# A change to a kernel

A Trainium2 kernel in raw Bass. Each change is traced through the code before it is run; then its result is given, and at the end why.

## The inputs

From the reference program:

~~~python
kernel_name = 'mk_metaformer_d1_conv_nchw512_r4_4e329b'
~~~

The reference program's inputs, by name, type and shape:

~~~text
x: float32 [4, 128, 32, 32]
L0_conv_w_scale1: float32 [32, 128, 1, 1]
L0_conv_gn1_g: float32 [32]
L0_conv_gn1_b: float32 [32]
L0_conv_w_cata: float32 [9, 32, 3, 3]
L0_conv_w_catb: float32 [9, 32, 3, 3]
L0_conv_w_catc: float32 [9, 32, 3, 3]
L0_conv_w_catd: float32 [9, 32, 3, 3]
L0_conv_w_scale2: float32 [32, 160, 1, 1]
L0_conv_gn2_g: float32 [32]
L0_conv_gn2_b: float32 [32]
L0_conv_w_scale3: float32 [128, 32, 1, 1]
L0_conv_gn3_g: float32 [128]
L0_conv_gn3_b: float32 [128]
L0_ffn_gate_w: float32 [8, 128]
L0_ffn_w1: float32 [8, 512, 128]
L0_ffn_b1: float32 [8, 512]
L0_ffn_w2: float32 [8, 128, 512]
L0_ffn_b2: float32 [8, 128]
~~~

## The kernel

This version passes the check below. Parts that the changes do not touch are left out, as marked.

~~~python
from contextlib import ExitStack
import concourse.bass as bass
import numpy as np
from concourse import mybir
from concourse.alu_op_type import AluOpType as ALU
ACT = mybir.ActivationFunctionType
F32 = mybir.dt.float32
F16 = mybir.dt.float16
I32 = mybir.dt.int32
U32 = mybir.dt.uint32
AX_X = mybir.AxisListType.X
P = 128
B, C, HH, WW = 4, 128, 32, 32
HW = HH * WW
T = B * HW
CI = 32
KK = 9
DILS = (1, 4, 8, 12)
ND = len(DILS)
PAD = max(DILS)
WP = HH + 2 * PAD
HALF = HW // 2
RH = HH // 2
PT = HW // P
TT = T // P
E, HID = 8, 512
HC = HID // P
NQ = 2 * TT
STEP = 2 * P
NJ = (2 * T + E * (STEP - 1)) // STEP
LN_C_EPS, GN_EPS, LN_T_EPS = 1e-6, 1e-5, 1e-5
SX = 2.0 ** 7
SW = 2.0 ** 8
SF = 2.0 ** 12
COLS = {}
def _cols():
    at = 0
    for name, n in (("gn", 6), ("w1", CI), ("gate", E), ("wcat", KK * ND * KK), ("w2", 5 * CI),
                    ("w3", C), ("ident", P), ("avg", P), ("group", P), ("fold", 4 * KK), ("iota8", E),
                    ("count", NJ), ("row", 1)):
        COLS[name] = (at, at + n)
        at += n
    return at
NS = _cols()
WX = {"w1": (0, HID), "w2": (HID, 2 * HID), "b1": (2 * HID, 2 * HID + HC), "b2": (2 * HID + HC, 2 * HID + HC + 1)}
NWX = WX["b2"][1]
# ... lines 47 to 49 left out
def shape_constants():
    c32 = np.zeros((P, NS - COLS["ident"][0]), np.float32)
    base = COLS["ident"][0]
    def put(name, value, rows=P):
        a, b = COLS[name]
        c32[:rows, a - base:b - base] = value
# ... lines 56 to 64 left out
    put("count", np.arange(1, NJ + 1))
    put("row", np.arange(P)[:, None])
    c16 = np.zeros((P, NC16), np.float16)
    c16[:, 0:P] = np.eye(P)
# ... lines 69 to 77 left out
def build(nc, x, small, c16, experts, out):
    ctx = ExitStack()
    with ctx:
        def sb(name, shape, dt=F32):
            return ctx.enter_context(nc.sbuf_tensor(name, shape, dt))
        def sem(name):
            return ctx.enter_context(nc.semaphore(name))
        X = sb("X", [P, T])
        prm = sb("prm", [P, NS])
        k16 = sb("k16", [P, NC16], F16)
        SCR = sb("SCR", [P, 2 * TT * C + STEP])
        RG = sb("RG", [P, P + E])
        WC1 = sb("WC1", [P, CI])
        WCS = sb("WCS", [P, 2, KK * ND * KK], F16)
        WCB = sb("WCB", [P, KK, ND, P // 2], F16)
        W2B = sb("W2B", [P, 5, P])
        W3Z = sb("W3Z", [P, B, P])
        MV = sb("MV", [P, 4, HW])
        MSQ, VAR, LOG = MV[:, 0, :], MV[:, 1, :], MV[:, 2:4, :]
        Z = sb("Z", [P, HW])
        RX = sb("RX", [P, 2 * WP * WP])
        XD = RX[:, 0:WP * WP].rearrange("p (h w) -> p h w", w=WP)
        XP = [RX[:, (2 + i) * WP * WP // 2:(3 + i) * WP * WP // 2].bitcast(F16).rearrange("p (h w) -> p h w", w=WP)
              for i in range(2)]
        HI = [slice(0, P // 2), slice(P // 2, P)]
        LO = HI[::-1]
        XTL = RX[:, 0:TT * (C + E)].rearrange("p (t n) -> p t n", t=TT)
        st = sb("st", [P, 2, 6])
        aff = sb("aff", [P, 16])
        FE = sb("FE", [P, 2, PT * B * KK])
        mx = sb("mx", [P, ND, PT * B])
        FHL = sb("FHL", [P, ND, PT * B * KK, 2], F16)
        FT = sb("FT", [P, ND, HW], F16)
        PRF = sb("PRF", [P, 8 * HW + STEP])
        PR = PRF[:, 0:8 * HW].rearrange("p (a n) -> p a n", a=8)
        DIRECT = MV[:, 0:2, :]
        SUM1, SUM2, RING, OWN = PR[:, 0:2, :], PR[:, 2:4, :], PR[:, 4:7, :], PR[:, 7, :]
        R3 = PR[:, 0:4, :]
        NROW = C
        XN = SCR[:, TT * C:TT * C + TT * NROW].rearrange("p (t n) -> p t n", n=NROW)
        XSQ = PR[:, 0:T // HW, :].rearrange("p a n -> p (a n)")
        Y2 = Z
        Y3_BANK = (0, 2, 6, 0)
        TOKEN_BANK = (5, 2, 3)
        OHN, RUN = 16, 4
        NRUN = OHN // RUN
        OHR = SCR[:, 0:TT * C].bitcast(F16).rearrange("p (m i r n) -> p m i r n", i=NRUN, r=P, n=RUN)
        OHQ = PR[:, :, :].rearrange("p a n -> p (a n)")[:, 0:3 * TT * NQ].bitcast(F16).rearrange(
            "p (m v i q n) -> p m v i q n", v=3, i=NRUN, q=NQ, n=RUN)
        WIDE = RX[:, TT * (C + E):2 * WP * WP].bitcast(F16)
        IOTA_R = WIDE[:, 0:P * RUN].rearrange("p (r n) -> p r n", n=RUN)
        YIN = SCR[:, 0:2 * TT * C].rearrange("p (j t c) -> p j t c", j=2, c=C)
        CMB = PR[:, 0:2, :].rearrange("p s (i n) -> p s i n", n=C)
        OUT = PR[:, 2:4, :]
# ... lines 132 to 150 left out
        dsti = sb("dsti", [P, 3, NQ], I32)
        gates = sb("gates", [P, 2, TT])
        NR = 8
        NWE = 4
        GX = RX[:, 0:NR * C].rearrange("p (r n) -> p r n", r=NR)
        YS = RX[:, NR * C:2 * NR * C].rearrange("p (r n) -> p r n", r=NR)
        WE = RX[:, 2 * NR * C:2 * NR * C + NWE * NWX].rearrange("p (s n) -> p s n", s=NWE)
        XTA, YTA = SCR, PRF
        GF = MV[:, 2:4, :]
        GY = MV[:, 0, :].rearrange("p (s n) -> p s n", n=C)
        PS = ctx.enter_context(nc.psum_tensor("PS", [P, 8, 512], F32))
        xr = nc.dram_tensor("token_rows", [T, NROW], F32).ap()
        yr = nc.dram_tensor("expert_rows", [2 * T, C], F32).ap()
        def prm_(name):
            a, b = COLS[name]
            return prm[:, a:b]
        def k16_(name):
            a, b = C16[name]
            return k16[:, a:b]
        def bank(i, n=512):
            return PS[:, i, 0:n]
        def banks2(i):
            return PS[:, i:i + 2, :].rearrange("p a n -> p (a n)")
        def tap_view(t, d, k, r0=0, rows=HH):
            oy, ox = PAD + d * (k // 3 - 1) + r0, PAD + d * (k % 3 - 1)
            return t[:, oy:oy + rows, ox:ox + WW]
        def plane(v):
            return v.rearrange("p (h w) -> p h w", w=WW)
        small_in, c16_in = sem("small_in"), sem("c16_in")
        w_in = [sem(f"w_in{w}") for w in range(4)]
        x_in = [sem(f"x_in{b}") for b in range(B)]
        wmean_done = sem("wmean_done")
        wc_ready = sem("wc_ready")
        wcb_ready, w2b_ready, w3z_ready = sem("wcb_ready"), sem("w2b_ready"), sem("w3z_ready")
        zero_done = sem("zero_done")
        xsq_done = sem("xsq_done")
        mean_done, u_done, msq_done = sem("mean_done"), sem("u_done"), sem("msq_done")
        mean2_done, var_done, std_done = sem("mean2_done"), sem("var_done"), sem("std_done")
        gvar_done, gstd_done, gaff_done = sem("gvar_done"), sem("gstd_done"), sem("gaff_done")
        xd_done, xh_done, xl_done = sem("xd_done"), sem("xh_done"), sem("xl_done")
        logit_done, log_done, tlog_done = sem("logit_done"), sem("log_done"), sem("tlog_done")
        fsub_done, fexp_done, fhl_done = sem("fsub_done"), sem("fexp_done"), sem("fhl_done")
        fmax_done, fsum_done, frec_done, fn_done, fhi_done = (sem(n) for n in (
            "fmax_done", "fsum_done", "frec_done", "fn_done", "fhi_done"))
        ft_done, ftc_done = sem("ft_done"), sem("ftc_done")
        fb_done, prod_done, acc_done = sem("fb_done"), sem("prod_done"), sem("acc_done")
        ring_used, own_used = sem("ring_used"), sem("own_used")
        oh_done, ohp_done, wide_done, gscale_done = sem("oh_done"), sem("ohp_done"), sem("wide_done"), sem("gscale_done")
        ln_done = sem("ln_done")
        gn2v_done, gn2s_done, gn2a_done, y2_done = sem("gn2v_done"), sem("gn2s_done"), sem("gn2a_done"), sem("y2_done")
        y3_done, gs_done, gm_done = sem("y3_done"), sem("gs_done"), sem("gm_done")
        gn3v_done, gn3s_done, gn3a_done = sem("gn3v_done"), sem("gn3s_done"), sem("gn3a_done")
        r3_done, x1_done = sem("r3_done"), [sem(f"x1_done{b}") for b in range(B)]
        tok_done, tokc_done = sem("tok_done"), sem("tokc_done")
        tstat_done, tvar_done, tstd_done, taff_done = sem("tstat_done"), sem("tvar_done"), sem("tstd_done"), sem("taff_done")
        xn_done, rows_out = sem("xn_done"), [sem(f"rows_out{b}") for b in range(B)]
        gsub_done, gexp_done = sem("gsub_done"), sem("gexp_done")
        mask_done, rank_done = sem("mask_done"), sem("rank_done")
        scatter_ready = sem("scatter_ready")
        zeros_done, si_done = sem("zeros_done"), sem("si_done")
        qr_done, ohr_done, ohq_done = sem("qr_done"), sem("ohr_done"), sem("ohq_done")
        dest_done, steps_done, pad_done = sem("dest_done"), sem("steps_done"), sem("pad_done")
        gather_ready = sem("gather_ready")
        g_in = [sem(f"g_in{j}") for j in range(8)]
        y_out = [sem(f"y_out{j}") for j in range(8)]
        xt_done, xtc_done, h_done, gelu_done = sem("xt_done"), sem("xtc_done"), sem("h_done"), sem("gelu_done")
        y_done, yt_done, to_done, ys_done = sem("y_done"), sem("yt_done"), sem("to_done"), sem("ys_done")
        y_in = [sem(f"y_in{i}") for i in range(2 * B)]
        comb_done, ot_done, fin_done = sem("comb_done"), sem("ot_done"), sem("fin_done")
        gates_done, gated_done = sem("gates_done"), sem("gated_done")
        dve_step, pool_step = sem("dve_step"), sem("pool_step")
        out_done = [sem(f"out_done{b}") for b in range(B)]
        pool_held = sem("pool_held")
        PLAN = ('SsDssEsss', 'SsDssEsss', 'SsDssEsss', 'SPsPsDsPE')
        NPR = ND * KK
        def of_kind(kinds, n):
            return sum(1 for m in range(n) if PLAN[m // KK][m % KK] in kinds)
        FB_BANK = (2, 3, 4)
        def product_buffer(n):
            d, kind = n // KK, PLAN[n // KK][n % KK]
            return {"S": SUM2[:, d % 2, :], "D": SUM1[:, d % 2, :], "E": OWN, "s": RING[:, of_kind("s", n) % 3, :],
                    "P": DIRECT[:, of_kind("P", n) % 2, :]}[kind]
        TOP = 3
        SOFTMAX_STEPS = (0, 1, 2, 3, 4, 6)
        FILTERS_AT = 2 * TOP + 8
        LOGITS_AT = (8, 9, 9, 10, 11, 12, 12, 13, 14)
        FIRST_FILTERS_AFTER = 5
        ACCUMULATE = []
        for n in range(NPR):
            d, kind = n // KK, PLAN[n // KK][n % KK]
            for h in range(2):
                if kind == "E":
                    ACCUMULATE.append((2 * n + 7 + h, d, "D", h))
                if kind == "P":
                    ACCUMULATE.append((2 * n + 3 + h, d, n, h))
                if n % KK == KK - 1:
                    ACCUMULATE.append((2 * n + h + (14 if d < ND - 1 else 4), d, "S", h))
        ACCUMULATE.sort(key=lambda a: a[0])
        def accumulated(d, what):
            return 2 + [a[1:] for a in ACCUMULATE].index((d, what, 1))
        NPAIR = NQ // 2
        OLAG = 1
        SCATTERS_FROM = 14
        def complete(m):
            if m >= NJ:
                return 2 * T
            return STEP * m - max(min((STEP - 1) * f, STEP * m - 2 * T // E * f) for f in range(E))
        LAST_WRITE = [min(m for m in range(NJ + 1) if complete(m) >= STEP * (k + 1)) for k in range(NPAIR)]
        def turned_out_by(j):
            begun = (j + 3) // 2 if j < NPAIR - 3 else NPAIR // 2 + 3 * (j - NPAIR + 4) // 2
            return min(begun, sum(1 for m in LAST_WRITE if m <= j - OLAG))
        def turned_by(j):
            return min(NPAIR, j + 3 if j >= 0 else 1)
        def part(j, name):
            a, b = WX[name]
            return WE[:, j % NWE, a:b]
        def first_layer(j, c):
            at = (c % 2) * STEP
            return PS[:, 2 + 2 * (j % 2) + c // 2, at:at + STEP]
        IN, OUT_T = PS[:, 0, 0:STEP], PS[:, 1, 0:STEP]
        def second_layer(j):
            return PS[:, 6 + j % 2, 0:STEP]
        def column(engine, j):
            return nc.values_load(ati[0:1, 1, j:j + 1], engines=(engine,), min_val=0, max_val=2 * T - 1,
                                  skip_runtime_bounds_check_because="a step begins at a slot of its expert")
        def load_outputs(engine, b, h):
            t0 = b * PT + h * PT // 2
            engine.dma_start(YIN[:, :, t0:t0 + PT // 2, :].rearrange("p c t n -> p c (t n)"),
                             yr.rearrange("(p c t) n -> p c (t n)", c=2, t=TT)[:, :, t0 * C:(t0 + PT // 2) * C]
                             ).then_inc(y_in[2 * b + h], 16)
        block = ctx.enter_context(nc.Block())
        @block.sync
        def _(sp):
            sp.dma_start(prm[:, :], small).then_inc(small_in, 16)
            for b in (1, 3):
                sp.dma_start(X[:, b * HW:(b + 1) * HW], x[b]).then_inc(x_in[b], 16)
            for b in range(B):
                sp.wait_ge(xn_done, PT * (b + 1))
                sp.dma_start(xr[b * HW:(b + 1) * HW, :].rearrange("(i p) n -> p i n", p=P),
                             XN[:, b * PT:(b + 1) * PT, :]).then_inc(rows_out[b], 16)
            sp.wait_ge(steps_done, 2)
            for j in range(NJ):
                if j >= NWE:
                    sp.wait_ge(yt_done, j - NWE + 1)
                e = nc.values_load(ati[0:1, 0, j:j + 1], engines=(mybir.EngineType.SP,), min_val=0, max_val=E - 1,
                                   skip_runtime_bounds_check_because="a minimum with E - 1 bounds it")
                sp.dma_start(WE[:, j % NWE, :], experts[:, bass.ds(e, 1), :].rearrange("p e n -> p (e n)")
                             ).then_inc(w_in[j % NWE], 16)
            for j in range(NR):
                sp.wait_ge(y_out[j], 16 * ((NQ - 1 - j) // NR + 1))
            for b in range(B):
                load_outputs(sp, b, 0)
            for b in range(B):
                for h in range(2):
                    sp.wait_ge(fin_done, 2 * b + h + 1)
                    sp.dma_start(out[b][:, h * HALF:(h + 1) * HALF],
                                 OUT[:, b % 2, h * HALF:(h + 1) * HALF]).then_inc(out_done[b], 16)
            for b in range(B):
                sp.wait_ge(out_done[b], 32)
        @block.gpsimd
        def _(pool):
            for t in (XD, XP[0], XP[1], WCB, W2B, W3Z):
                ap = t[:, :, :] if len(t.shape) == 3 else t[:, :, :, :].rearrange("p a b c -> p a (b c)")
                nc.gpsimd.memset(ap, 0.0).then_inc(zero_done, 1)
            for d in range(ND):
                for n in range(d * KK, (d + 1) * KK):
                    if PLAN[d][n % KK] == "s":
                        pool.wait_ge(prod_done, 2 * n + 2)
                        if of_kind("s", n) > of_kind("s", d * KK):
                            pool.wait_ge(ring_used, of_kind("s", n))
                        nc.gpsimd.tensor_tensor(SUM2[:, d % 2, :], SUM2[:, d % 2, :], product_buffer(n),
                                                ALU.add).then_inc(ring_used, 1)
            steps = [0]
            def chain(ins):
                steps[0] += 1
                ins.then_inc(pool_step, 1)
                pool.wait_ge(pool_step, steps[0])
            def token_variance(b):
                s = slice(b * PT, (b + 1) * PT)
                me, ve, mo, vo = (st4[:, s, k] for k in (1, 2, 4, 5))
                pool.wait_ge(tstat_done, b + 1)
                chain(nc.gpsimd.tensor_tensor(ts[:, 0, s], me, mo, ALU.subtract))
                chain(nc.gpsimd.tensor_tensor(ts[:, 0, s], ts[:, 0, s], ts[:, 0, s], ALU.mult))
                chain(nc.gpsimd.tensor_scalar(ts[:, 0, s], ts[:, 0, s], C / 4.0, None, ALU.mult))
                chain(nc.gpsimd.tensor_tensor(ts[:, 1, s], ve, vo, ALU.add))
                chain(nc.gpsimd.tensor_tensor(ts[:, 1, s], ts[:, 1, s], ts[:, 0, s], ALU.add))
                nc.gpsimd.tensor_scalar(ts[:, 1, s], ts[:, 1, s], 1.0 / C, LN_T_EPS, ALU.mult,
                                        ALU.add).then_inc(tvar_done, 1)
                chain(nc.gpsimd.tensor_tensor(ts[:, 2, s], me, mo, ALU.add))
                chain(nc.gpsimd.tensor_scalar(ts[:, 2, s], ts[:, 2, s], -0.5, None, ALU.mult))
                pool.wait_ge(tstd_done, b + 1)
                nc.gpsimd.tensor_tensor(nb[:, s], ts[:, 2, s], rN[:, s], ALU.mult).then_inc(taff_done, 1)
            pool.wait_ge(logit_done, ND)
            nc.gpsimd.tensor_copy(IOTA_R, k16_("iota").unsqueeze(2).to_broadcast([P, P, RUN])).then_inc(wide_done, 1)
            s = slice(HW, 2 * HW)
            pool.wait_ge(r3_done, 2)
            nc.gpsimd.tensor_tensor(X[:, s], X[:, s], R3[:, 1, :], ALU.add).then_inc(x1_done[1], 1)
            for b in range(B):
                token_variance(b)
            pool.wait_ge(gsub_done, 1)
            nc.gpsimd.tensor_tensor(gw[:, 2, :], gw[:, 2, :], rN, ALU.mult).then_inc(gscale_done, 1)
            pool.wait_ge(gexp_done, 1)
            nc.gpsimd.tensor_scalar(gw[:, 4, :], gw[:, 3, :], 1.0, None, ALU.add).then_inc(gscale_done, 1)
            pool.wait_ge(gates_done, 1)
            nc.gpsimd.tensor_tensor(gates[:, 1, :], gw[:, 3, :], gates[:, 0, :], ALU.mult).then_inc(gates_done, 1)
            for b in range(B):
                pool.wait_ge(rows_out[b], 16)
            def gather(q):
                if q >= NR and q % 2 == 0:
                    pool.wait_ge(xt_done, (q - NR) // 2 + 1)
                    pool.sem_inc(pool_held, 1)
                nc.gpsimd.indirect_dma_start(GX[:, q % NR, :], None, xr, bass.IndirectOffsetOnAxis(
                    ap=dsti[:, 1, q:q + 1].bitcast(U32), axis=0)).then_inc(g_in[q % NR], 16)
            def scatter(q):
                if q % 2 == 0:
                    pool.wait_ge(ys_done, q // 2 + 1)
                    pool.sem_inc(pool_held, 1)
                nc.gpsimd.indirect_dma_start(yr, bass.IndirectOffsetOnAxis(ap=dsti[:, 2, q:q + 1].bitcast(U32), axis=0),
                                             YS[:, q % NR, :], None).then_inc(y_out[q % NR], 16)
            pool.wait_ge(gather_ready, 1)
            pool.sem_inc(pool_held, 1)
            for q in range(SCATTERS_FROM):
                gather(q)
            pool.wait_ge(scatter_ready, 1)
            pool.sem_inc(pool_held, 1)
            for q in range(SCATTERS_FROM, NQ):
                gather(q)
                if (q - SCATTERS_FROM) % 2 == 1:
                    scatter((q - SCATTERS_FROM) // 2)
            for q in range((NQ - SCATTERS_FROM) // 2, NQ):
                scatter(q)
        @block.scalar
        def _(act):
            steps = [0]
            def inverse_std(out_, var, done):
                steps[0] += 1
                nc.scalar.activation(out_, var, ACT.Ln).then_inc(ln_done, 1)
                act.wait_ge(ln_done, steps[0])
                nc.scalar.activation(out_, out_, ACT.Exp, scale=-0.5).then_inc(done, 1)
            nc.scalar.preload_act_table_set("natural_log_exp_and_others")
            for b in (0, 2):
                act.dma_start(X[:, b * HW:(b + 1) * HW], x[b]).then_inc(x_in[b], 16)
            act.dma_start(k16[:, :], c16).then_inc(c16_in, 16)
            for b in range(B):
                act.wait_ge(x_in[b], 16)
                nc.scalar.activation(XSQ[:, b * HW:(b + 1) * HW], X[:, b * HW:(b + 1) * HW],
                                     ACT.Square).then_inc(xsq_done, 1)
            for h in range(2):
                act.wait_ge(mean_done, h + 1)
                nc.scalar.activation(MSQ[:, h * HALF:(h + 1) * HALF], bank(h), ACT.Square).then_inc(mean2_done, 1)
            for h in range(2):
                act.wait_ge(var_done, h + 1)
                inverse_std(MSQ[:, h * HALF:(h + 1) * HALF], VAR[:, h * HALF:(h + 1) * HALF], std_done)
            act.wait_ge(gvar_done, 1)
            inverse_std(aff[:, 3:4], aff[:, 1:2], gstd_done)
            act.wait_ge(gaff_done, 1)
            act.wait_ge(zero_done, 3)
            inner = (slice(PAD, PAD + HH), slice(PAD, PAD + WW))
            nc.scalar.activation(XD[(slice(None),) + inner], plane(Z[:, :]), ACT.Relu,
                                 bias=aff[:, 5:6], scale=aff[:, 4:5]).then_inc(xd_done, 1)
            r = HI[1]
            nc.scalar.activation(XP[1][(r,) + inner], plane(Z[r, :]), ACT.Relu,
                                 bias=aff[r, 7:8], scale=aff[r, 6:7]).then_inc(xh_done, 1)
            def evacuate_logits(d):
                act.wait_ge(logit_done, d + 1)
                if d >= 2:
                    act.wait_ge(tlog_done, d - 1)
                for h in range(2):
                    nc.scalar.activation(LOG[:, d % 2, h * HALF:(h + 1) * HALF], PS[:, h, :],
                                         ACT.Copy, scale=1.0 / (SX * SW)).then_inc(log_done, 1)
            def exponential(d):
                act.wait_ge(fsub_done, d + 1)
                nc.scalar.activation(FE[:, d % 2, :], FE[:, d % 2, :], ACT.Exp).then_inc(fexp_done, 1)
                act.wait_ge(fn_done, d + 1)
                nc.scalar.activation(FHL[:, d, :, 0], FE[:, d % 2, :], ACT.Copy).then_inc(fhi_done, 1)
            def evacuate_filters(d):
                act.wait_ge(ft_done, d + 1)
                nc.scalar.activation(FT[0:8 * KK, d, :], PS[0:8 * KK, 5, :].bitcast(F16), ACT.Copy).then_inc(ftc_done, 1)
            for d in range(ND):
                evacuate_logits(d)
                exponential(d)
                evacuate_filters(d)
# ... lines 433 to 436 left out
            def relu3(images):
                part = slice(images[0], images[-1] + 1)
                act.wait_ge(gn3v_done, images[-1] + 1)
                inverse_std(mv3[:, 5, part], mv3[:, 4, part], gn3s_done)
                act.wait_ge(gn3a_done, images[-1] + 1)
                for b in images:
                    nc.scalar.activation(R3[:, b, :], banks2(Y3_BANK[b]), ACT.Relu,
                                         bias=mv3[:, 8, b:b + 1], scale=mv3[:, 7, b:b + 1]).then_inc(r3_done, 1)
            def evacuate_tokens(b, groups=range(PT // 2)):
                for g in (b * PT // 2 + i for i in groups):
                    act.wait_ge(tok_done, g + 1)
                    nc.scalar.activation(XTL[:, 2 * g:2 * g + 2, :].rearrange("p a n -> p (a n)"),
                                         PS[:, TOKEN_BANK[g % 3], 0:2 * (C + E)], ACT.Copy).then_inc(tokc_done, 1)
            def token_scale(b):
                act.wait_ge(tvar_done, b + 1)
                inverse_std(gw[:, 0, b * PT:(b + 1) * PT], ts[:, 1, b * PT:(b + 1) * PT], tstd_done)
            def token_norm(b, tiles=range(PT)):
                act.wait_ge(taff_done, b + 1)
                for t in (b * PT + i for i in tiles):
                    nc.scalar.activation(XN[:, t, 0:C], XTL[:, t, 0:C], ACT.Identity, bias=nb[:, t:t + 1],
                                         scale=rN[:, t:t + 1]).then_inc(xn_done, 1)
            relu3((0, 1, 2))
            evacuate_tokens(0)
            relu3((3,))
            evacuate_tokens(1)
            token_scale(0)
            evacuate_tokens(2)
            for i in range(PT // 2):
                evacuate_tokens(3, (i,))
                token_norm(0, (2 * i, 2 * i + 1))
            for b in range(1, B):
                token_scale(b)
                token_norm(b)
            act.wait_ge(gscale_done, 1)
            nc.scalar.activation(gw[:, 3, :], gw[:, 2, :], ACT.Exp).then_inc(gexp_done, 1)
            act.wait_ge(gscale_done, 2)
            nc.scalar.activation(gw[:, 4, :], gw[:, 4, :], ACT.Ln).then_inc(gexp_done, 1)
            act.wait_ge(gexp_done, 2)
            nc.scalar.activation(gates[:, 0, :], gw[:, 4, :], ACT.Exp, scale=-1.0).then_inc(gates_done, 1)
            for m in range(2 * TT // OHN):
                act.wait_ge(oh_done, m + 1)
                nc.scalar.activation(OHQ[:, m, 1, :, :, :], OHQ[:, m, 2, :, :, :], ACT.Copy, scale=prm_("row")).then_inc(ohp_done, 1)
            nc.scalar.preload_act_table_set("gelu_and_others")
            def turned(k):
                act.wait_ge(xt_done, k + 1)
                nc.scalar.activation(XTA[:, k * STEP:(k + 1) * STEP], IN, ACT.Copy).then_inc(xtc_done, 1)
            def gelu(j):
                act.wait_ge(w_in[j % NWE], 16 * (j // NWE + 1))
                act.wait_ge(h_done, j + 1)
                for c in range(HC):
                    last = nc.scalar.activation(GF[:, j % 2, c * STEP:(c + 1) * STEP], first_layer(j, c),
                                                ACT.Gelu, bias=part(j, "b1")[:, c:c + 1])
                last.then_inc(gelu_done, 1)
            act.wait_ge(steps_done, 2)
            for b in range(B):
                act.wait_ge(rows_out[b], 16)
            for k in range(turned_by(-1)):
                turned(k)
            for j in range(NJ):
                gelu(j)
                for k in range(turned_by(j - 1), turned_by(j)):
                    turned(k)
            act.wait_ge(gates_done, 2)
            for j in range(NR):
                act.wait_ge(y_out[j], 16 * ((NQ - 1 - j) // NR + 1))
            for b in range(B):
                load_outputs(act, b, 1)
            for b in range(B):
                for h in range(2):
                    n = 2 * b + h
                    act.wait_ge(y_in[n], 16)
                    if n >= 2:
                        act.wait_ge(comb_done, n - 1)
                    for i in range(PT // 2):
                        t = b * PT + h * PT // 2 + i
                        last = nc.scalar.activation(GY[:, (n % 2) * PT // 2 + i, :], YIN[:, 0, t, :], ACT.Copy,
                                                    scale=gates[:, 0, t:t + 1])
                    last.then_inc(gated_done, 1)
        @block.vector
        def _(dve):
            steps = [0]
            def chain(ins):
                steps[0] += 1
                ins.then_inc(dve_step, 1)
                dve.wait_ge(dve_step, steps[0])
            nc.vector.memset(XTA[:, 2 * T:2 * T + STEP], 0.0).then_inc(pad_done, 1)
            dve.wait_ge(small_in, 16)
            a, g = COLS["w1"][0], COLS["gate"][0]
            nc.vector.tensor_copy(RG[:, 0:P], prm_("ident"))
            dve.wait_ge(wmean_done, 1)
            nc.vector.tensor_tensor(WC1[:, :], prm_("w1"), bank(7, CI), ALU.subtract).then_inc(wc_ready, 1)
            nc.vector.tensor_tensor(RG[:, P:P + E], prm_("gate"), PS[:, 7, CI:CI + E], ALU.subtract).then_inc(wc_ready, 1)
            chain(nc.vector.tensor_scalar(WCS[:, 0, :], prm_("wcat"), SW, None, ALU.mult))
            chain(nc.vector.scalar_tensor_tensor(WCS[:, 1, :], prm_("wcat"), SW, WCS[:, 0, :], ALU.mult, ALU.subtract))
            dve.wait_ge(zero_done, 6)
            for b in range(B):
                rows = slice(b * CI, (b + 1) * CI)
                for s in range(2):
                    o = 2 * KK * s + KK * (b % 2)
                    nc.vector.tensor_copy(WCB[rows, :, :, o:o + KK], WCS[rows, s, :].rearrange(
                        "p (t d k) -> p t d k", t=KK, d=ND)).then_inc(wcb_ready, 1)
                w2 = prm_("w2").rearrange("p (s o) -> p s o", s=5)
                nc.vector.tensor_copy(W2B[rows, 0, b * CI:(b + 1) * CI], w2[rows, 0, :]).then_inc(w2b_ready, 1)
                nc.vector.tensor_scalar(W2B[rows, 1:5, b * CI:(b + 1) * CI], w2[rows, 1:5, :], 1.0 / SF, None,
                                        ALU.mult).then_inc(w2b_ready, 1)
                nc.vector.tensor_copy(W3Z[rows, b, :], prm_("w3")[rows, :]).then_inc(w3z_ready, 1)
            for h in range(2):
                s = slice(h * HALF, (h + 1) * HALF)
                dve.wait_ge(mean2_done, h + 1)
                dve.wait_ge(msq_done, h + 1)
                nc.vector.scalar_tensor_tensor(VAR[:, s], bank(4 + h), LN_C_EPS, MSQ[:, s], ALU.add,
                                               ALU.subtract).then_inc(var_done, 1)
            for h in range(2):
                s = slice(h * HALF, (h + 1) * HALF)
                dve.wait_ge(std_done, h + 1)
                dve.wait_ge(u_done, h + 1)
                chain(nc.vector.tensor_tensor(Z[:, s], bank(2 + h), MSQ[:, s], ALU.mult))
                chain(nc.vector.bn_stats(st[:, h, :], Z[:, s]))
            gn = prm_("gn")
            chain(nc.vector.bn_aggr(aff[:, 0:2], st[:, :, :].rearrange("p a b -> p (a b)")))
            nc.vector.tensor_scalar(aff[:, 1:2], aff[:, 1:2], GN_EPS, None, ALU.add).then_inc(gvar_done, 1)
            dve.wait_ge(gstd_done, 1)
            chain(nc.vector.tensor_tensor(aff[:, 4:5], aff[:, 3:4], gn[:, 0:1], ALU.mult))
            chain(nc.vector.tensor_tensor(aff[:, 5:6], aff[:, 4:5], aff[:, 0:1], ALU.mult))
            chain(nc.vector.tensor_tensor(aff[:, 5:6], gn[:, 1:2], aff[:, 5:6], ALU.subtract))
            nc.vector.tensor_scalar(aff[:, 6:8], aff[:, 4:6], SX, None, ALU.mult).then_inc(gaff_done, 1)
            dve.wait_ge(xd_done, 1)
            inner = (slice(PAD, PAD + HH), slice(PAD, PAD + WW))
            chain(nc.vector.tensor_scalar(XP[0][(HI[0],) + inner], XD[(HI[0],) + inner], SX, None, ALU.mult))
            for i in range(2):
                if i == 1:
# ... lines 568 to 620 left out
            chain(nc.vector.bn_aggr(aff[:, 0:2], st[:, :, :].rearrange("p a b -> p (a b)")))
            nc.vector.tensor_scalar(aff[:, 1:2], aff[:, 1:2], GN_EPS, None, ALU.add).then_inc(gn2v_done, 1)
            dve.wait_ge(gn2s_done, 1)
            chain(nc.vector.tensor_tensor(aff[:, 4:5], aff[:, 3:4], gn[:, 2:3], ALU.mult))
            chain(nc.vector.tensor_tensor(aff[:, 5:6], aff[:, 4:5], aff[:, 0:1], ALU.mult))
            nc.vector.tensor_tensor(aff[:, 5:6], gn[:, 3:4], aff[:, 5:6], ALU.subtract).then_inc(gn2a_done, 1)
            def channel_stats(b):
                dve.wait_ge(y3_done, b + 1)
                for h in range(2):
                    last = nc.vector.bn_stats(st3[:, b, h, :], bank(Y3_BANK[b] + h))
                chain(last)
                chain(nc.vector.bn_aggr(mv3[:, 0:2, b], st3[:, b, :, :].rearrange("p a b -> p (a b)")))
            def channel_squares(a, b):
                m = mv3[:, :, a:b]
                chain(nc.vector.tensor_tensor(m[:, 2, :], m[:, 0, :], m[:, 0, :], ALU.mult))
                nc.vector.tensor_tensor(m[:, 1, :], m[:, 1, :], m[:, 2, :], ALU.add).then_inc(gs_done, b - a)
            def group_norm3(a, b):
                m = mv3[:, :, a:b]
                dve.wait_ge(gm_done, b)
                chain(nc.vector.tensor_copy(m[:, 2:4, :], bank(4, 2 * (b - a)).rearrange("p (v b) -> p v b", v=2)))
                chain(nc.vector.tensor_tensor(m[:, 4, :], m[:, 2, :], m[:, 2, :], ALU.mult))
                nc.vector.scalar_tensor_tensor(m[:, 4, :], m[:, 3, :], GN_EPS, m[:, 4, :], ALU.add,
                                               ALU.subtract).then_inc(gn3v_done, b - a)
                dve.wait_ge(gn3s_done, 1 + (a > 0))
                chain(nc.vector.tensor_scalar(m[:, 7, :], m[:, 5, :], gn[:, 4:5], None, ALU.mult))
                chain(nc.vector.tensor_tensor(m[:, 8, :], m[:, 7, :], m[:, 2, :], ALU.mult))
                nc.vector.tensor_scalar(m[:, 8, :], m[:, 8, :], -1.0, gn[:, 5:6], ALU.mult,
                                        ALU.add).then_inc(gn3a_done, b - a)
            def residual(b):
                s = slice(b * HW, (b + 1) * HW)
                dve.wait_ge(r3_done, b + 1)
                nc.vector.tensor_tensor(X[:, s], X[:, s], R3[:, b, :], ALU.add).then_inc(x1_done[b], 1)
            def token_stats(b):
                for i in range(PT):
                    if i % 2 == 0:
                        dve.wait_ge(tokc_done, (b * PT + i) // 2 + 1)
                    last = nc.vector.bn_stats(st4[:, b * PT + i, :], XTL[:, b * PT + i, 0:C])
                last.then_inc(tstat_done, 1)
# ... lines 659 to 670 left out
            def te(v):
                return v.rearrange("p (t e) -> p t e", e=E)
# ... lines 673 to 679 left out
                def wide(v):
                    return v[:, a:b].unsqueeze(2).to_broadcast([P, n, E])
                def largest(L, top, first, onehot):
                    chain(nc.vector.tensor_reduce(top[:, a:b], L, AX_X, ALU.max))
                    chain(nc.vector.tensor_tensor(eq[:, a:b, :], L, wide(top), ALU.is_equal))
                    chain(nc.vector.scalar_tensor_tensor(code[:, a:b, :], eq[:, a:b, :], -float(E), i8, ALU.mult, ALU.add))
                    chain(nc.vector.tensor_reduce(first[:, a:b], code[:, a:b, :], AX_X, ALU.min))
                    chain(nc.vector.tensor_tensor(onehot[:, a:b, :], code[:, a:b, :], wide(first), ALU.is_equal))
# ... lines 688 to 720 left out
            chain(nc.vector.tensor_copy(si[:, 0, :], slot[:, :]))
            chain(nc.vector.tensor_scalar(si[:, 1, :], si[:, 0, :], 7, None, ALU.arith_shift_right))
            nc.vector.tensor_scalar(si[:, 2, :], si[:, 0, :], P - 1, None, ALU.bitwise_and).then_inc(si_done, 1)
            nc.vector.tensor_copy(q16[:, :], si[:, 1, :]).then_inc(qr_done, 1)
            dve.wait_ge(si_done, 1)
# ... lines 726 to 728 left out
            for m in range(2 * TT // OHN):
                s = slice(m * OHN, (m + 1) * OHN)
                def over(v, k):
                    return v.rearrange("p (i n) -> p i n", n=RUN).unsqueeze(2).to_broadcast([P, NRUN, k, RUN])
                def each(v, k):
                    return v.unsqueeze(1).to_broadcast([P, NRUN, k, RUN])
# ... lines 735 to 738 left out
                nc.vector.tensor_tensor(OHQ[:, m, 0, :, :, :], OHQ[:, m, 2, :, :, :], over(k16_("iota")[:, s], NQ),
                                        ALU.mult).then_inc(ohq_done, 1)
            chain(nc.vector.tensor_scalar(e8i[:, 0, :], size, float(STEP - 1), None, ALU.add))
            chain(nc.vector.tensor_scalar(e8i[:, 1, :], e8i[:, 0, :], 8, None, ALU.arith_shift_right))
            chain(nc.vector.tensor_copy(nst, e8i[:, 1, :]))
            chain(nc.vector.tensor_tensor(held, larger, per_other(nst), ALU.mult))
# ... lines 745 to 752 left out
            wide_step = step.unsqueeze(2).to_broadcast([P, NJ, E])
            chain(nc.vector.tensor_tensor(begun, wide_step, each_step(nfirst), ALU.is_ge))
            chain(nc.vector.tensor_tensor(past, wide_step, each_step(tend), ALU.is_ge))
            dve.wait_ge(dest_done, 1)
            chain(nc.vector.tensor_copy(dst[:, :], PS[:, 4, NQ:2 * NQ]))
            chain(nc.vector.scalar_tensor_tensor(dsti[:, 0, :], bank(4, NQ), float(P), dst[:, :], ALU.mult, ALU.add))
            nc.vector.tensor_scalar(dsti[:, 1, :], dsti[:, 0, :], T - 1, None, ALU.bitwise_and).then_inc(gather_ready, 1)
            nc.vector.scalar_tensor_tensor(dsti[:, 2, :], dst[:, :], float(2 * TT), bank(4, NQ), ALU.mult,
                                           ALU.add).then_inc(scatter_ready, 1)
            chain(nc.vector.tensor_tensor(within, begun, past, ALU.subtract))
            chain(nc.vector.tensor_tensor(begun, within, each_step(prm_("iota8")), ALU.mult))
            chain(nc.vector.tensor_tensor(past, within, each_step(short), ALU.mult))
            chain(nc.vector.tensor_reduce(at[:, 1, :], begun, AX_X, ALU.add))
            chain(nc.vector.tensor_reduce(at[:, 2, :], past, AX_X, ALU.add))
            nc.vector.tensor_copy(ati[:, 0, :], at[:, 1, :]).then_inc(steps_done, 1)
            nc.vector.scalar_tensor_tensor(ati[:, 1, :], step, float(STEP), at[:, 2, :], ALU.mult, ALU.add).then_inc(steps_done, 1)
            def finish(j):
                dve.wait_ge(w_in[j % NWE], 16 * (j // NWE + 1))
                dve.wait_ge(y_done, j + 1)
                if j >= 1:
                    dve.wait_ge(yt_done, j)
                s = column(mybir.EngineType.DVE, j)
                nc.vector.tensor_scalar(YTA[:, bass.ds(s, STEP)], second_layer(j), part(j, "b2"), None,
                                        ALU.add).then_inc(yt_done, 1)
            def turned_out(k):
                s = 2 * k % NR
                dve.wait_ge(to_done, k + 1)
                if 2 * k >= NR:
                    for r in (s, s + 1):
                        dve.wait_ge(y_out[r], 16 * (2 * k // NR))
                nc.vector.tensor_copy(YS[:, s:s + 2, :].rearrange("p r n -> p (r n)"), OUT_T).then_inc(ys_done, 1)
            dve.wait_ge(steps_done, 2)
            for j in range(NJ + OLAG):
                out = range(turned_out_by(j - 1), turned_out_by(j))
                for k in out[:-1]:
                    turned_out(k)
                if j >= OLAG:
                    finish(j - OLAG)
                for k in out[-1:]:
                    turned_out(k)
            for k in range(turned_out_by(NJ + OLAG - 1), NPAIR):
                turned_out(k)
            dve.wait_ge(gates_done, 2)
            for b in range(B + 1):
                if b < B:
                    if b >= 2:
                        dve.wait_ge(ot_done, 2 * (b - 1))
                    for h in range(2):
                        dve.wait_ge(y_in[2 * b + h], 16)
                        dve.wait_ge(gated_done, 2 * b + h + 1)
                        for i in range(PT // 2):
                            t = b * PT + h * PT // 2 + i
                            last = nc.vector.scalar_tensor_tensor(CMB[:, b % 2, h * PT // 2 + i, :], YIN[:, 1, t, :],
                                                                  gates[:, 1, t:t + 1], GY[:, h * PT // 2 + i, :],
                                                                  ALU.mult, ALU.add)
                        last.then_inc(comb_done, 1)
                if b >= 1:
                    c = b - 1
                    if c >= 2:
                        dve.wait_ge(out_done[c - 2], 32)
                    for h in range(2):
                        dve.wait_ge(ot_done, 2 * c + h + 1)
                        nc.vector.tensor_tensor(OUT[:, c % 2, h * HALF:(h + 1) * HALF], bank(2 * (c % 2) + h),
                                                X[:, c * HW + h * HALF:c * HW + (h + 1) * HALF], ALU.add).then_inc(fin_done, 1)
        @block.tensor
        def _(pe):
            pe.wait_ge(small_in, 16)
            nc.tensor.matmul(bank(7, CI + E), prm_("avg"), prm[:, COLS["w1"][0]:COLS["gate"][1]],
                             start=True, stop=True).then_inc(wmean_done, 1)
            def per_image(first_bank, lhs, rhs, done, wait=None):
                for h in range(2):
                    for b in range(B):
                        if wait:
                            wait(b)
                        last = nc.tensor.matmul(PS[b * CI:(b + 1) * CI, first_bank + h, :], lhs,
                                                rhs[:, b * HW + h * HALF:b * HW + (h + 1) * HALF], start=True, stop=True)
                    last.then_inc(done, 1)
            per_image(0, prm_("avg")[:, 0:CI], X, mean_done, lambda b: pe.wait_ge(x_in[b], 16))
            per_image(4, prm_("avg")[:, 0:CI], XSQ, msq_done, lambda b: pe.wait_ge(xsq_done, b + 1))
            pe.wait_ge(wc_ready, 1)
            per_image(2, WC1[:, :], X, u_done)
            def keep_busy(n, b):
                for _ in range(n):
                    nc.tensor.matmul(bank(b), k16_("ident"), k16_("sel")[:, 0:HALF], start=True, stop=True)
            def logits(d, tap):
                if tap == 0 and d >= 1:
                    pe.wait_ge(log_done, 2 * d)
                for h in range(2):
                    for i, t in enumerate(XP):
                        if d == 0 and tap == 0 and h == 0:
                            pe.wait_ge(xl_done, i + 1)
                        last = nc.tensor.matmul(PS[i * (P // 2):(i + 1) * (P // 2), h, :], WCB[:, tap, d, :],
                                                tap_view(t, DILS[d], tap, h * RH, RH), start=(tap == 0), stop=(tap == KK - 1))
                if tap == KK - 1:
                    last.then_inc(logit_done, 1)
            def turn_logits(d, i):
                if i % (PT // 2) == 0:
                    pe.wait_ge(log_done, 2 * d + 1 + (i > 0))
                    if d >= 1:
                        pe.wait_ge(ftc_done, d)
                last = nc.tensor.matmul(PS[:, 5, i * B * KK:(i + 1) * B * KK], LOG[:, d % 2, i * P:(i + 1) * P],
                                        prm_("fold"), start=True, stop=True)
                if i == PT - 1:
                    last.then_inc(tlog_done, 1)
            def turn_filters(d):
                pe.wait_ge(fhl_done, d + 1)
                w = 2 * B * KK
                for i in range(PT):
                    last = nc.tensor.transpose(PS[0:w, 5, i * (P // 2):(i + 1) * (P // 2)].bitcast(F16),
                                               FHL[:, d, :, :].rearrange("p a b -> p (a b)")[:, i * w:(i + 1) * w],
                                               k16_("ident"))
                last.then_inc(ft_done, 1)
            def spread(g):
                n, h = g // 2, g % 2
                d, k = n // KK, n % KK
                if k == 0 and h == 0:
                    pe.wait_ge(ftc_done, d + 1)
                if g >= 3:
                    pe.wait_ge(prod_done, g - 2)
                nc.tensor.matmul(bank(FB_BANK[g % 3]), k16_("sel")[0:8 * KK, k * P:(k + 1) * P],
                                 FT[0:8 * KK, d, h * HALF:(h + 1) * HALF], start=True, stop=True).then_inc(fb_done, 1)
            def accumulate(d, what, h):
                if what == "S":
                    pe.wait_ge(ring_used, of_kind("s", (d + 1) * KK))
                    source = SUM2[:, d % 2, :]
                elif what == "D":
                    pe.wait_ge(own_used, d + 1)
                    source = SUM1[:, d % 2, :]
                else:
                    pe.wait_ge(prod_done, 2 * what + h + 1)
                    source = product_buffer(what)
                nc.tensor.matmul(bank(6 + h), W2B[:, 1 + d, :], source[:, h * HALF:(h + 1) * HALF], start=False,
                                 stop=(d, what, h) == [a[1:] for a in ACCUMULATE if a[3] == h][-1]).then_inc(acc_done, 1)
# ... lines 886 to 917 left out
            def third_conv(b):
                if b == 0:
                    pe.wait_ge(w3z_ready, B)
                    pe.wait_ge(y2_done, 1)
                    pe.wait_ge(prod_done, 2 * NPR)
                if b == 3:
                    pe.wait_ge(r3_done, 1)
                for h in range(2):
                    last = nc.tensor.matmul(bank(Y3_BANK[b] + h), W3Z[:, b, :], Y2[:, h * HALF:(h + 1) * HALF],
                                            start=True, stop=True)
                last.then_inc(y3_done, 1)
            def group_means(a, b):
                pe.wait_ge(gs_done, b)
                nc.tensor.matmul(bank(4, 2 * (b - a)), prm_("group"), mv3[:, 0:2, a:b],
                                 start=True, stop=True).then_inc(gm_done, b - a)
            def tokens(b):
                pe.wait_ge(x1_done[b], 1)
                for g in range(b * PT // 2, (b + 1) * PT // 2):
                    if g == 1:
                        pe.wait_ge(r3_done, 2)
                    if g >= 3:
                        pe.wait_ge(tokc_done, g - 2)
                    for i in range(2):
                        t = 2 * g + i
                        last = nc.tensor.matmul(PS[:, TOKEN_BANK[g % 3], i * (C + E):(i + 1) * (C + E)],
                                                X[:, t * P:(t + 1) * P], RG[:, :], start=True, stop=True)
                    last.then_inc(tok_done, 1)
# ... lines 945 to 955 left out
            nc.tensor.matmul(bank(0, E * TT), k16_("before"), mask16[:, :], start=True, stop=True)
# ... lines 957 to 966 left out
            def turn_in(k):
                if k >= 1:
                    pe.wait_ge(xtc_done, k)
                for i in range(2):
                    q = 2 * k + i
                    pe.wait_ge(g_in[q % NR], 16 * (q // NR + 1))
                    last = nc.tensor.transpose(IN[:, i * P:(i + 1) * P], GX[:, q % NR, :], prm_("ident"))
                last.then_inc(xt_done, 1)
            def hidden(j):
                pe.wait_ge(w_in[j % NWE], 16 * (j // NWE + 1))
                pe.wait_ge(xtc_done, min(j + 1, NPAIR))
                s = column(mybir.EngineType.PE, j)
                for c in range(HC):
                    last = nc.tensor.matmul(first_layer(j, c), part(j, "w1")[:, c * P:(c + 1) * P],
                                            XTA[:, bass.ds(s, STEP)], start=True, stop=True)
                last.then_inc(h_done, 1)
            def output(j):
                pe.wait_ge(gelu_done, j + 1)
                if j >= 2:
                    pe.wait_ge(yt_done, j - 1)
                for c in range(HC):
                    last = nc.tensor.matmul(second_layer(j), part(j, "w2")[:, c * C:(c + 1) * C],
                                            GF[:, j % 2, c * STEP:(c + 1) * STEP], start=(c == 0), stop=(c == HC - 1))
                last.then_inc(y_done, 1)
            def turn_out(k):
                pe.wait_ge(yt_done, LAST_WRITE[k])
                if k >= 1:
                    pe.wait_ge(ys_done, k)
                for i in range(2):
                    q = 2 * k + i
                    last = nc.tensor.transpose(OUT_T[:, i * P:(i + 1) * P], YTA[:, q * P:(q + 1) * P], prm_("ident"))
                last.then_inc(to_done, 1)
            pe.wait_ge(pad_done, 1)
            pe.wait_ge(scatter_ready, 1)
            turn_in(0)
            pe.wait_ge(steps_done, 2)
            for j in range(NJ + OLAG):
                if j < NJ:
                    hidden(j)
                out = range(turned_out_by(j - 1), turned_out_by(j))
                for k in out[:-1]:
                    turn_out(k)
                if j >= OLAG:
                    output(j - OLAG)
                for k in out[-1:]:
                    turn_out(k)
                if j < NJ:
                    for k in range(turned_by(j - 1), turned_by(j)):
                        turn_in(k)
            for k in range(turned_out_by(NJ + OLAG - 1), NPAIR):
                turn_out(k)
            for b in range(B):
                if b >= 2:
                    pe.wait_ge(fin_done, 2 * (b - 1))
                for h in range(2):
                    pe.wait_ge(comb_done, 2 * b + h + 1)
                    for i in range(PT // 2):
                        last = nc.tensor.transpose(PS[:, 2 * (b % 2) + h, i * P:(i + 1) * P],
                                                   CMB[:, b % 2, h * PT // 2 + i, :], prm_("ident"))
                    last.then_inc(ot_done, 1)
def kernel(**inputs):
    import concourse.bacc as _bacc
    from concourse.bass_utils import run_bass_kernel_spmd as _run
    a = {k.replace("L0_", ""): np.asarray(v) for k, v in inputs.items()}
    rep = lambda v: np.tile(v, (B, 1))
    col = lambda v, n: np.tile(v.reshape(-1, 1), (n, 1))
    wcat = np.stack([a[f"conv_w_cat{s}"].reshape(KK, CI, KK).transpose(1, 2, 0) for s in "abcd"], 2)
    c32, c16 = shape_constants()
    small = np.concatenate([
        col(a["conv_gn1_g"], B), col(a["conv_gn1_b"], B), col(a["conv_gn2_g"], B), col(a["conv_gn2_b"], B),
        col(a["conv_gn3_g"], 1), col(a["conv_gn3_b"], 1),
        a["conv_w_scale1"].reshape(CI, C).T, a["ffn_gate_w"].T,
        rep(wcat.reshape(CI, -1)),
        rep(a["conv_w_scale2"].reshape(CI, 5, CI).transpose(2, 1, 0).reshape(CI, -1)),
        rep(a["conv_w_scale3"].reshape(C, CI).T),
        c32], 1)
    arrays = {
        "x": a["x"].reshape(B, C, HW), "small": small, "c16": c16,
        "experts": np.concatenate([
            a["ffn_w1"].transpose(2, 0, 1),
            a["ffn_w2"].reshape(E, C, HC, P).transpose(3, 0, 2, 1).reshape(P, E, HID),
            a["ffn_b1"].reshape(E, HC, P).transpose(2, 0, 1),
            a["ffn_b2"].T.reshape(C, E, 1)], 2),
    }
    arrays = {k: np.ascontiguousarray(v) for k, v in arrays.items()}
    nc = _bacc.Bacc("TRN2", target_bir_lowering=False, num_devices=1)
    aps = {k: nc.dram_tensor(k, v.shape, mybir.dt.from_np(v.dtype), kind="ExternalInput").ap() for k, v in arrays.items()}
    out = nc.dram_tensor("out", [B, C, HW], F32, kind="ExternalOutput").ap()
    build(nc, out=out, **aps)
    r = _run(nc, [arrays], core_ids=[0])
    return r.results[0]["out"].reshape(B, C, HH, WW)
~~~

## The check

Each version is built for the chip and then run in the instruction-level simulator with its race detector on. The run must end, and the outputs must be finite and agree with the reference within bounds. A version can fail by a data race, a semaphore race, a deadlock, NaN or inf, wrong values, a read of memory that it has not written, or a refusal by the build. The simulator fills memory that was never written with NaN and refuses most reads of bytes that still belong to an earlier tile. The race detector takes semaphore waits and drains, with what follows from them, as order. Queue order serves between TensorE's matmuls and transposes, except in the row-tile case below; on another engine it does not order a compute instruction's write after an earlier compute instruction's read, whatever the distance. It also counts as data races, when nothing orders them, two engines on one PSUM bank and 32-partition quadrant, reads included; two matmuls from different row tiles of one tiling mode into one bank and quadrant; and two Pool instructions in which different Q7 cores both read or both write the same 16 partitions, the cores being counted from each operand's start partition. A wait on an engine's compute instruction covers its earlier compute instructions. Most reads of SBUF or PSUM bytes last written under another tensor's name are refused, padding included.

## Change 1, to the kernel above

~~~diff
--- before.py
+++ after.py
@@ -218,6 +218,7 @@
         y_in = [sem(f"y_in{i}") for i in range(2 * B)]
         comb_done, ot_done, fin_done = sem("comb_done"), sem("ot_done"), sem("fin_done")
         gates_done, gated_done = sem("gates_done"), sem("gated_done")
+        comb4_done = sem("comb4_done")
         dve_step, pool_step = sem("dve_step"), sem("pool_step")
         out_done = [sem(f"out_done{b}") for b in range(B)]
         pool_held = sem("pool_held")
@@ -379,6 +380,16 @@
                     scatter((q - SCATTERS_FROM) // 2)
             for q in range((NQ - SCATTERS_FROM) // 2, NQ):
                 scatter(q)
+            pool.wait_ge(gates_done, 2)
+            for b in range(B):
+                if b >= 2:
+                    pool.wait_ge(ot_done, 2 * (b - 1))
+                for h in range(2):
+                    t, i = b * PT + (h + 1) * PT // 2 - 1, (h + 1) * PT // 2 - 1
+                    pool.wait_ge(y_in[2 * b + h], 16)
+                    chain(nc.gpsimd.tensor_scalar(CMB[:, b % 2, i, :], YIN[:, 1, t, :], gates[:, 1, t:t + 1], None, ALU.mult))
+                    pool.wait_ge(gated_done, 2 * b + h + 1)
+                    nc.gpsimd.tensor_tensor(CMB[:, b % 2, i, :], CMB[:, b % 2, i, :], GY[:, i, :], ALU.add).then_inc(comb4_done, 1)
         @block.scalar
         def _(act):
             steps = [0]
@@ -507,6 +518,7 @@
                     act.wait_ge(y_in[n], 16)
                     if n >= 2:
                         act.wait_ge(comb_done, n - 1)
+                        act.wait_ge(comb4_done, n - 1)
                     for i in range(PT // 2):
                         t = b * PT + h * PT // 2 + i
                         last = nc.scalar.activation(GY[:, (n % 2) * PT // 2 + i, :], YIN[:, 0, t, :], ACT.Copy,
@@ -800,7 +812,7 @@
                     for h in range(2):
                         dve.wait_ge(y_in[2 * b + h], 16)
                         dve.wait_ge(gated_done, 2 * b + h + 1)
-                        for i in range(PT // 2):
+                        for i in range(PT // 2 - 1):
                             t = b * PT + h * PT // 2 + i
                             last = nc.vector.scalar_tensor_tensor(CMB[:, b % 2, h * PT // 2 + i, :], YIN[:, 1, t, :],
                                                                   gates[:, 1, t:t + 1], GY[:, h * PT // 2 + i, :],
@@ -1021,6 +1033,8 @@
                 for h in range(2):
                     pe.wait_ge(comb_done, 2 * b + h + 1)
                     for i in range(PT // 2):
+                        if i == PT // 2 - 1:
+                            pe.wait_ge(comb4_done, 2 * b + h + 1)
                         last = nc.tensor.transpose(PS[:, 2 * (b % 2) + h, i * P:(i + 1) * P],
                                                    CMB[:, b % 2, h * PT // 2 + i, :], prm_("ident"))
                     last.then_inc(ot_done, 1)
~~~

### Trace

1. The hunks, in order.
 - Hunk 1 adds one semaphore, `comb4_done`.
 - Hunk 2 adds a Pool loop after the last `scatter`. It waits on `gates_done`, `ot_done`, `y_in` and `gated_done`. It multiplies `YIN[:, 1, t, :]` by `gates[:, 1, t:t+1]` into `CMB[:, b % 2, i, :]`, adds `GY[:, i, :]` in place, and increments `comb4_done`.
 - Hunk 3 makes ScalarE also wait `comb4_done >= n - 1` before rewriting a half of `GY`.
 - Hunk 4 shortens the VectorE combine from four tiles per half to three.
 - Hunk 5 makes TensorE wait `comb4_done >= 2 * b + h + 1` before the fourth transpose of each half.

2. Semaphore budget. The printed `sem(...)` calls add up to 136 before the change: the 8-entry lists `g_in`, `y_out` and `y_in` give 24, `w_in`, `x_in`, `x1_done`, `rows_out` and `out_done` give 20, and single names give the rest. One more makes 137, against 256 in the Trainium skill's overview. No SBUF or PSUM is added.

3. Indices. `PT // 2` is 4. For b=0,h=0: t=3, i=3. For b=0,h=1: t=7, i=7. For b=2,h=0: t=19, i=3. For b=3,h=1: t=31, i=7. The old VectorE body at i=3 used t = 8b+4h+3 and slot 4h+3, giving 3, 7, 19 and 31 with slots 3, 7, 3 and 7. VectorE now does i=0..2, so every slot of a half is written by one engine. ScalarE writes `GY[:, (n % 2) * PT // 2 + i, :]`. With n = 2b+h, n % 2 equals h, and `(n % 2) * PT // 2` is 0 or 4, so slots 3 and 7 hold the tiles that Pool reads.

4. Does Pool read `gates` after it is written? `gates_done` rises once from ScalarE (`gates[:, 0, :]`) and once from Pool (`gates[:, 1, :]`). Pool's increment belongs to an instruction behind `pool.wait_ge(gates_done, 1)`, so the value 2 can only mean both. `pool.wait_ge(gates_done, 2)` therefore covers Pool's own write to plane 1.

5. Is `YIN[:, 1, t, :]` loaded? `load_outputs` moves both planes (`c=2`) for four tiles and adds 16 to `y_in[2 * b + h]`. Each of the eight semaphores gets one DMA: h=0 from SP, h=1 from ScalarE. For n=0 tiles 0..3 land, including t=3. For n=7 tiles 28..31 land, including t=31. Pool waits for the full 16, and each is a separate semaphore, so increments cannot mix.

6. Can Pool's first `CMB` write hit live bytes? `CMB` is `PR[:, 0:2, :]`, the first 2048 columns of `PRF`, which is also `YTA`. VectorE used to be the only writer here, so the new engine needs its own chain.
 - The last `finish` must be done. NJ = (8192 + 2040) // 256 = 39. `complete(38)` is 9728 − 1785 = 7943 (f=7), below 8192, so `LAST_WRITE[31]` is 39. `turn_out(31)` waits `yt_done >= 39`, that is, all dynamic writes.
 - The transposes reading `YTA` end with `to_done` = 32. VectorE `turned_out(31)` waits for that and raises `ys_done` to 32. Pool's `scatter(62)` waits `ys_done >= 32`.
 - Pool is therefore behind every TensorE read and VectorE write of `YTA`. It then also waits on `y_in`, issued only after all `y_out` counts.
 - Older users of `PRF` (`XSQ`, `R3`, `OHQ`) are on TensorE, VectorE and ScalarE ahead of these points; ScalarE is covered through `gelu_done`, which `output(j)` waits on before `y_done`. The suspicion closes with the `ys_done` wait in `scatter`.

7. Reuse of a `CMB` buffer. For b=2 Pool waits `ot_done >= 2`, both halves of image 0 transposed; for b=3 it waits `ot_done >= 4`, image 1. The value 2 comes from the last transpose of image 0, h=1, and TensorE matmuls complete in order, so slots 3 and 7 have both been read. The same chain orders the add for image 0 before the multiply for image 2, since the fourth transpose sits behind `comb4_done`. For b=0 and 1 the two buffers are fresh, per step 6.

8. The Pool pair itself. `chain` puts a `pool_step` increment on the multiply and waits for its count; `steps[0]` continues from `token_variance`, the only earlier user, so the count matches. The add then reads landed `CMB` bytes. The next multiply goes to another slot (3, then 7, then the other buffer), so it meets neither a read nor a write of the unfinished add. All operands start at partition 0 over 128 partitions, so each Q7 core keeps its own 16.

9. Legality. Every operand is in SBUF and fp32, so the ban on GpSimd in PSUM is not touched. The `tensor_scalar` call form (scalar, `None`, op) is already used on Pool with immediates. The new part is a `[P, 1]` scalar operand. The Trainium skill describes such operands for VectorE and does not state a limit for GpSimd, so a small doubt remains about the build. Nothing printed refuses it.

10. `GY` read after write and write after read. Pool's add waits `gated_done >= 2b+h+1`; ScalarE raises it on the last of four copies, in its FIFO, so slot 3 or 7 is written. Back the other way, n=2 rewrites slots 0..3 after `comb_done >= 1` and `comb4_done >= 1`: Pool's add for n=0. n=5 waits for 4, which is n=3 done, the same half. n=7 waits for 6, which is n=5. Both reading engines are covered. In plane 1 of `YIN` nothing is written after the load.

11. VectorE after shortening. `last` is now i=2 and carries `comb_done`, once per half. It no longer vouches for tile 3, and both consumers of that meaning, TensorE and ScalarE, gained a `comb4_done` wait. Does `fin_done` or the `OUT` write depend on it? `OUT` is `PR[:, 2:4, :]`, apart from `CMB`, and waits `ot_done`, which follows the fourth transpose.

12. TensorE. For n=0 it waits `comb_done >= 1`, transposes slots 0..2, waits `comb4_done >= 1`, then slot 3. For n=7 the values are 8 and 8, and eight Pool increments exist. The split group of transposes writes disjoint column blocks of one bank; VectorE reads that bank only after `ot_done`. At b=2 the bank is freed by `fin_done >= 2`.

13. Is there a cycle? Pool n needs `gated_done` n+1; ScalarE n needs both combines of n−2. TensorE n needs both combines of n; Pool at image b needs transposes of image b−2 only. VectorE at iteration b+1 combines image b+1 and then finishes image b. For b=2: VectorE waits `ot_done >= 2`, which needs Pool n=0 and 1, which need `gated_done` 1 and 2, and ScalarE gives those with no wait on either combine. TensorE at b=2 waits `fin_done >= 2`, given in VectorE's iteration 1. Every dependence points to a lower or equal index with no loop back. The loads do not wait on the new Pool work, and all scatters precede it in Pool's queue.

14. Values. Multiply then add in fp32 gives `YIN1 * gate1 + GY`, the same expression as before. The omitted lines (choose, shape_constants, softmax among them) are upstream and are not altered.

15. Weighing. No fault was found. The riskiest access is Pool's first write into `CMB` over the old `YTA` bytes, closed by `pool.wait_ge(ys_done, q // 2 + 1)` at q=62 with `LAST_WRITE[31]` = 39. The second is `GY` reuse, closed by the added `act.wait_ge(comb4_done, n - 1)`. The remaining doubt is the pointer scalar on Pool. The forecast is a pass.

Verdict before the run: it passes the check (chance of passing: 91 in 100).

### Result

The version passed the check. It also gave the right result on a Trainium2 chip.

## Why change 1 passed

A near version failed with a data race:

~~~text
RaceCondition: Single-core race (core 0)
READ(gates) without proper synchronization with prior op WRITE(gates) which is Pool instruction #73, but this READ is only synchronized with Pool instructions through #72.
Prior Instruction I-591 :  PL TensorTensor wait:S[gates_done]>=1 out=[dt.float32@gates_set+32:[[64, 128], [1, 32]]] in=[dt.float32@gw_set+96:[[288, 128], [1, 32]], dt.float32@gates_set:[[64, 128], [1, 32]]] op=AluOpType.mult  update:S[gates_done]++1
[cut]
~~~

From that version to this one:

~~~diff
--- before.py
+++ after.py
@@ -381,4 +381,5 @@
             for q in range((NQ - SCATTERS_FROM) // 2, NQ):
                 scatter(q)
+            pool.wait_ge(gates_done, 2)
             for b in range(B):
                 if b >= 2:
~~~

The new Pool loop reads `gates[:, 1, t:t + 1]`, which Pool itself wrote much earlier in `nc.gpsimd.tensor_tensor(gates[:, 1, :], gw[:, 3, :], gates[:, 0, :], ALU.mult).then_inc(gates_done, 1)`. Queue position does not order that read after the write for the checker. `pool.wait_ge(gates_done, 2)` does: ScalarE gives one increment, the Pool multiply gives the other and itself waits for 1, so the count 2 includes the write.

The near version lacked only that line. Its message names the write: Pool instruction #73, I-591, `out` at `gates_set+32`, that is plane 1. It says the READ is covered only through #72. It does not print the reader. Likely it is the first new `tensor_scalar`: its wait on `y_in[0]` comes from a load issued by SP, and SP never waits on `gates_done`. ScalarE's loads do come after `act.wait_ge(gates_done, 2)`, but they serve only the second halves.

The rule comes from the message and the stated check. The Trainium skill warns of stale Pool reads across different cores; here all operands start at partition 0, so each core reads its own partitions. Harm to the near version on a chip is not run.

The other risks are closed by `scatter`'s `ys_done` wait for the first writes of `CMB`, by the `ot_done` wait for its reuse, and by the added `comb4_done` waits for `GY` and the fourth transpose.

The trace in hindsight. The forecast was right. Step 4 decided it: it found that the count of 2 covers Pool's own write, which is the pair in the near version's message.

Step 6 is false in "Older users of `PRF` (`XSQ`, `R3`, `OHQ`) are on TensorE, VectorE and ScalarE": Pool also reads `R3[:, 1, :]`, inside the columns of `CMB`, in its residual add. That read is ordered through `x1_done[1]`, on which TensorE waits in `tokens(1)`, well before `ys_done` reaches 32.

The recount agrees elsewhere: 136 semaphores before, NJ 39, `complete(38)` 7943, `LAST_WRITE[31]` 39, eight `comb4_done` increments.

The result settles step 9's doubt: the `[P, 1]` scalar operand on Pool builds and gives right values on the chip. Step 14 set the left-out lines aside as unaltered.

To carry over. When work is moved to an engine that itself wrote one of the operands earlier, check that a semaphore wait or an explicit drain covers that own write before the first read, on the first trip too, and do not count on queue order or on waits that serve only some trips.
